# A change to a kernel

A Trainium2 kernel in raw Bass. Each change is traced through the code before it is run; then its result is given, and at the end why.

## The inputs

From the reference program:

~~~python
kernel_name = 'mk_conv_preact_d2_conv_nchw1024_r4_b82f04'
~~~

The reference program's inputs, by name, type and shape:

~~~text
x: float32 [16, 256, 16, 16]
L0_conv_cheb: float32 [3, 256, 256]
L0_conv_Theta: float32 [3, 16, 16]
L0_conv_W1: float32 [16]
L0_conv_W2: float32 [16, 16]
L0_conv_W3: float32 [16]
L0_conv_b_s: float32 [1, 256, 256]
L0_conv_V_s: float32 [256, 256]
L0_conv_U1: float32 [256]
L0_conv_U2: float32 [16, 256]
L0_conv_U3: float32 [16]
L0_conv_b_e: float32 [1, 16, 16]
L0_conv_V_e: float32 [16, 16]
L0_conv_tw: float32 [16, 16, 1, 3]
L0_conv_tb: float32 [16]
L0_conv_rw: float32 [16, 16]
L0_conv_rb: float32 [16]
L0_conv_gamma: float32 [16]
L0_conv_beta: float32 [16]
L1_conv_gate_w: float32 [8, 256]
L1_conv_w1: float32 [8, 256, 256]
L1_conv_w2: float32 [8, 256, 256]
L1_conv_w3: float32 [8, 256, 256]
~~~

## The kernel

This version passes the check below. Parts that the changes do not touch are left out, as marked.

~~~python
from contextlib import ExitStack
import concourse.bass as bass
from concourse import mybir
F32 = mybir.dt.float32
I32 = mybir.dt.int32
BF16 = mybir.dt.bfloat16
ALU = mybir.AluOpType
ACT = mybir.ActivationFunctionType
AX = mybir.AxisListType.X
P = 128
B, N, F, T = 16, 256, 16, 16
C = N // P
FT = F * T
TH = P // F
# ... lines 15 to 22 stand in the diff
CAP = TOKENS + P
ROW = N + 2
TILES = 2 * TOKENS // P + E
EPS = 1e-5
BITS = E.bit_length() - 1
AHEAD = 6
START = 2
ID, TRI, ONE, GRP = 0, P, 2 * P, 3 * P
BLK = 4 * P
DSC = BLK + TH + 4
EBASE = DSC + E
TIDX = EBASE + E
PCOL = TIDX + TILES
REP = PCOL + 1
NCONST = REP + FT
SIZES = dict(theta=K * 16, rw=16, tw=3 * 16, w2=T, w3=1, tb=16, rb=16, gamma=T, beta=T,
             u3=F, uu=C * 48, gate=C * E, vet=T, bet=T, w1=1)
COL, NSMALL = {}, 0
# ... lines 41 to 47 left out
class Steps:
    def __init__(self, eng, sem, turn, per_turn):
        self.eng, self.sem, self.base, self.per, self.n = eng, sem, turn * per_turn, per_turn, 0
    def __call__(self, ins):
        ins.then_inc(self.sem, 1)
        self.n += 1
        self.eng.wait_ge(self.sem, self.base + self.n)
    def then(self, ins):
        ins.then_inc(self.sem, 1)
        self.n += 1
        yield
        self.eng.wait_ge(self.sem, self.base + self.n)
    def close(self):
        assert self.n == self.per, (self.n, self.per)
def weave(*chains, along=()):
    chains = list(chains)
    while chains:
        for chain in tuple(chains):
            if next(chain, chains) is chains:
                chains.remove(chain)
        for chain in along:
            next(chain, None)
# ... lines 70 to 77 left out
def build(nc, x, consts, small, cheb, vst, bst, w13t, w2t, xrows, yrows, out):
    with ExitStack() as ctx:
        def sb(name, shape, dt=F32):
            return ctx.enter_context(nc.sbuf_tensor(name, [P] + shape, dt))
        def sem(name):
            return ctx.enter_context(nc.semaphore(name))
        bank = [ctx.enter_context(nc.psum_tensor(f"bank{i}", [P, 512], F32)) for i in range(8)]
        cst = sb("cst", [NCONST])
        sml = sb("sml", [NSMALL])
        xs = sb("xs", [B, C, FT])
# ... lines 88 to 95 left out
        thetabd = sb("thetabd", [K, TH, 16])
        rwbd = sb("rwbd", [TH, 16])
        convm = sb("convm", [H, BAND])
        convt = sb("convt", [2, BAND])
        negb = sb("negb", [16])
        tri = sb("tri", [P], BF16)
        one = sb("one", [P], BF16)
# ... lines 103 to 108 left out
        A = work[:, zs:zs + As].rearrange("p (b c k n) -> p b c k n", b=2, c=C, k=K)
        y = work[:, zs + As:].rearrange("p (b c n) -> p b c n", b=2, c=C)
        xn = work[:, 0:xs1].rearrange("p (b c n) -> p b c n", b=GB, c=C)
        uq = work[:, xs1:xs1 + GB * FT].rearrange("p (j f) -> p j f", f=F)
        st6 = sb("st6", [GB * C, 6])
        mv = sb("mv", [GB * C, 2])
        gd = sb("gd", [4, GB * C])
        gr = sb("gr", [2, GB * C])
        ca = sb("ca", [2, GB, T])
# ... lines 118 to 121 left out
        gh = sb("gh", [B, H, 48])
# ... lines 123 to 159 left out
        def over_xT(*shape):
            size = 1
            for d in shape:
# ... lines 163 to 165 left out
            names = " ".join("abcd"[:len(shape)])
            return a.rearrange(f"p ({names}) -> p {names}", **dict(zip(names.split(), shape)))
# ... lines 168 to 173 left out
        dn = over_xT(2, 4, 1)
        used[0] = 0
        yy = over_xT(4, 2, TT, N)
        ym = over_xT(4, TT, N)
# ... lines 178 to 190 stand in the diff
                 "b_y b_cen b_sq b_var b_dn b_x1 b_st b_g1 b_q b_g2 b_nb b_xn b_tk b_tkc b_gt b_gtc b_lg "
                 "b_sh b_ex b_M b_pf b_slot b_sc b_gb b_xb").split()
        s = {n: sem(n) for n in names}
        v_ln = sem("v_ln"); v_gn = sem("v_gn"); v_rt = sem("v_rt"); v_rt2 = sem("v_rt2"); v_rt3 = sem("v_rt3"); v_lq = sem("v_lq"); v_gq = sem("v_gq")
        p_x1 = sem("p_x1"); v_mx = sem("v_mx")
        sc_done = [sem("sc_done0"), sem("sc_done1")]
        v_tb = sem("v_tb"); tables = sem("tables"); fill_rows = sem("fill_rows"); fill_ready = sem("fill_ready"); fill_done = sem("fill_done")
        d_ym = sem("d_ym"); c_ld = [sem("c_ld0"), sem("c_ld1")]; c_in = sem("c_in"); c_tr = sem("c_tr"); c_xc = sem("c_xc"); c_up = sem("c_up")
        c_gl = sem("c_gl"); c_h = sem("c_h"); c_ht = sem("c_ht"); c_hc = sem("c_hc"); c_dn = sem("c_dn"); c_y = sem("c_y"); c_dd = sem("c_dd")
        c_de = sem("c_de"); c_di = sem("c_di")
        c_st = [sem(f"c_st{i}") for i in range(4)]; c_out = sem("c_out")
        d_ld = [sem(f"d_ld{i}") for i in range(4)]; d_in = sem("d_in"); d_s = sem("d_s"); d_tr = sem("d_tr")
        d_o = sem("d_o"); d_st = [sem("d_st0"), sem("d_st1")]
        cs = lambda a, n: cst[:, a:a + n]
        sm = lambda name: sml[:, COL[name]:COL[name] + SIZES[name]]
        ident = cs(ID, P)
        blk = cs(BLK + 2, TH)
        x_v = x.rearrange("b (c p) f t -> p b c (f t)", p=P)
        out_v = out.rearrange("b (c p) f t -> p b c (f t)", p=P)
        y_v = yrows[0:2 * TOKENS, :].rearrange("(w b k p) n -> p w b k n", w=2, b=B, k=TT)
        def fill_behind(eng, experts):
            for e in experts:
                r = eng.value_load(filli[0:1, e:e + 1], min_val=e * CAP, max_val=e * CAP + TOKENS)
                eng.dma_start(xrows[bass.ds(r, P), :], fill[:]).then_inc(fill_done, 16)
        block = ctx.enter_context(nc.Block())
        @block.sync
# ... lines 217 to 230 stand in the diff
            for dst, src in ((w13, w13t), (w2, w2t)):
                sp.dma_start(dst[:], src).then_inc(ld_m, 16)
            sp.wait_ge(fill_ready, 1)
            sp.dma_start(xrows[E * CAP:E * CAP + P, :], fill[:]).then_inc(fill_done, 16)
            sp.wait_ge(fill_rows, 1)
            fill_behind(sp, range(E // 2))
            sp.wait_ge(tables, 1)
            sp.wait_ge(fill_done, 16 * (E + 1))
            for q in range(2):
                sp.wait_ge(sc_done[q], 16 * 2 * TT * (B // 2))
            def load_tile(t, q):
                r = sp.value_load(itab[0:1, 1, bass.ds(t, 1)], min_val=0, max_val=E * CAP)
                sp.dma_start(xt[:, q], xrows[bass.ds(r, P), :]).then_inc(c_ld[q], 16)
            load_tile(0, 0)
            load_tile(1, 1)
            with sp.Fori(0, TILES // 2 - 1) as i:
                for q in range(2):
                    sp.wait_ge(c_ld[q], 16 * (i + 1))
                    sp.sem_inc(c_in, 1)
                    sp.wait_ge(c_tr, 2 * i + (q + 1))
                    sp.wait_ge(c_de, 2 * i + (q + 1))
                    load_tile(2 * i + (q + 2), q)
            for q in range(2):
                sp.wait_ge(c_ld[q], 16 * (TILES // 2))
                sp.sem_inc(c_in, 1)
            for q in range(4):
                sp.wait_ge(c_st[q], 16 * (TILES // 4))
            def load_d(b, q):
                sp.dma_start(yy[:, q, 0], y_v[:, 0, b]).then_inc(d_ld[q], 16)
                sp.dma_start(yy[:, q, 1], y_v[:, 1, b]).then_inc(d_ld[q], 16)
            def landed(q, pairs):
                sp.wait_ge(d_ld[q], 32 * pairs)
                sp.sem_inc(d_in, 1)
# ... lines 264 to 267 left out
            with sp.Fori(0, B // 4 - 1) as i:
                for q in range(4):
                    landed((q + 2) % 4, i + (1 if q < 2 else 2))
                    sp.wait_ge(d_s, 4 * i + (q + 1 + START))
                    load_d(4 * i + (q + 4), q)
            landed(2, B // 4)
            landed(3, B // 4)
        @block.tensor
        def _(pe):
            mm = nc.tensor.matmul
            for n in "b_gh b_pr b_L b_tr b_z b_main b_conv b_g1 b_g2 b_tk b_gt b_lg b_pf".split():
# ... lines 279 to 285 stand in the diff
            def norm_var(g):
                pe.wait_ge(a_q, g + 1)
                mm(bank[0][:, 0:GB * C], cs(GRP, P), gd[:, 2], start=True, stop=True).then_inc(a_var, 1)
            def turn_x(g, j):
                pe.wait_ge(a_xnv, GB * g + (j + 1))
                pe.wait_ge(a_xna, GB * g + (j + 1))
                pe.wait_ge(a_xT, GB * g + (j + 1))
                for h in range(H):
                    for c in range(C):
                        last = nc.tensor.transpose(bank[1 + j % 2][:, (h * C + c) * P:(h * C + c + 1) * P],
# ... lines 296 to 308 stand in the diff
                last.then_inc(a_pr, 1)
            def temporal_logits(g):
                pe.wait_ge(a_th, g + 1)
                pe.nop(nofuse=True)
                mm(bank[5][0:T, 0:GB * T], sml[0:T, COL["vet"]:COL["vet"] + T],
                   eb[0:T, 1].rearrange("p b t -> p (b t)"), start=True, stop=True).then_inc(a_er, 1)
            def turn_attention(g):
                pe.wait_ge(a_et, g + 1)
                pe.nop(nofuse=True)
                for j in range(GB):
                    last = mm(bank[6][0:T, j * (T + 1):(j + 1) * (T + 1)], eb[0:T, 0, j], i16w1[0:T, :],
                              start=True, stop=True)
                last.then_inc(a_ej, 1)
            def spread(g):
                pe.wait_ge(a_ec, g + 1)
                for h in range(H):
                    last = mm(bank[7][:, h * GB * (T + 1):(h + 1) * GB * (T + 1)],
                              cst[0:T, REP + h * P:REP + (h + 1) * P], ej[0:T].rearrange("p b t -> p (b t)"),
                              start=True, stop=True)
# ... lines 328 to 355 stand in the diff
                    pe.wait_ge(s["b_tkc"], done(b - 5))
                pe.wait_ge(s["b_gb"], done(b))
                for h in range(H):
                    last = mm(bank[0][0:48, 0:N], ghb[:, p, h], xT[:, b, h], start=(h == 0), stop=(h == H - 1))
                last.then_inc(s["b_gh"], 1)
            def product(b, p):
                pe.wait_ge(s["b_lr"], done(b))
                pe.wait_ge(s["b_exp"], done(b - 1))
                for c in range(C):
                    last = mm(bank[1][:, c * N:(c + 1) * N], lr[0:T, p, N + c * P:N + (c + 1) * P],
                              lr[0:T, p, 0:N], start=True, stop=True)
                last.then_inc(s["b_pr"], 1)
            def logits(b, p):
                pe.wait_ge(s["b_th"], done(b))
                for c in range(C):
                    for j in range(C):
                        last = mm(bank[1][:, c * N:(c + 1) * N], vs[:, j, c * P:(c + 1) * P], sg[:, p, j],
                                  start=(j == 0), stop=(j == C - 1))
                last.then_inc(s["b_L"], 1)
            def turn_softmax(b, p):
                pe.wait_ge(s["b_pn"], done(b))
                pe.wait_ge(s["b_A"], done(b - 1))
                if not isinstance(b, int) or b >= 4:
                    pe.wait_ge(s["b_sh"], done(b - 4))
                for m in range(C):
                    for n in range(C):
                        last = nc.tensor.transpose(bank[3][:, m * N + n * P:m * N + (n + 1) * P],
                                                   pn[:, n, m * P:(m + 1) * P], ident)
                last.then_inc(s["b_tr"], 1)
            def features(b, p, c):
                pe.wait_ge(s["b_xb"], done(b))
                for h in range(H):
                    pe.wait_ge(s["b_zc"], (b * 4 + (c * H + h)) + (START - 1))
                    mm(bank[4 + h][:, 0:K * P], xTb[:, p, h, c * P:(c + 1) * P],
                       thetabd[:].rearrange("p k t o -> p (k t o)"), start=True, stop=True).then_inc(s["b_z"], 1)
            def graph(b, p, h, c):
# ... lines 392 to 395 left out
                for k in range(K):
                    last = mm(bank[6][:, h * N:(h + 1) * N], z[:, p, c, k, h], A[:, p, c, k],
                              start=(c == 0 and k == 0), stop=(c == C - 1 and k == K - 1))
                if h == H - 1 and c == C - 1:
                    last.then_inc(s["b_main"], 1)
            def conv(b, p):
                pe.wait_ge(s["b_relu"], done(b))
                pe.wait_ge(s["b_y"], done(b - 1))
                for c in range(C):
# ... lines 405 to 409 left out
                    for h in range(H):
                        a = h * (FT - BAND)
                        last = mm(o[:, a:a + BAND], sgT[:, h, c * P:(c + 1) * P], convm[:, h],
# ... lines 413 to 418 left out
            def gn_var(b, p):
                pe.wait_ge(s["b_q"], done(b))
                mm(bank[2][:, 0:C], cs(GRP, P), gd2[:, 2], start=True, stop=True).then_inc(s["b_g2"], 1)
            def tokens(b, p):
                pe.wait_ge(s["b_xn"], done(b))
                pe.wait_ge(s["b_lr"], done(min(b + 4, B - 1) if isinstance(b, int) else b + 4))
                pe.wait_ge(s["b_A"], done(min(b + 3, B - 1) if isinstance(b, int) else b + 3))
                for c in range(C):
                    last = mm(bank[3][0:E, 0:FT], sm("gate")[:, c * E:(c + 1) * E], xn2[:, c], start=(c == 0),
                              stop=(c == C - 1))
                last.then_inc(s["b_gt"], 1)
                for k in range(TT):
                    for c in range(C):
                        last = nc.tensor.transpose(bank[0][:, k * N + c * P:k * N + (c + 1) * P],
                                                   xn2[:, c, k * P:(k + 1) * P], ident)
                last.then_inc(s["b_tk"], 1)
            def turn_logits(b, p):
                pe.wait_ge(s["b_gtc"], done(b))
                pe.nop(nofuse=True)
                for k in range(TT):
                    last = nc.tensor.transpose(bank[3][:, FT + k * E:FT + (k + 1) * E], lgT[0:E, k * P:(k + 1) * P],
                                               cst[0:E, ID:ID + E])
                last.then_inc(s["b_lg"], 1)
            def prefix(b, p):
                pe.wait_ge(s["b_nb"], done(min(b + 1, B - 1) if isinstance(b, int) else b + 1))
# ... lines 444 to 448 left out
                mm(bank[2][:, 80:80 + E], one[:], mb[:, 1], start=False, stop=True).then_inc(s["b_pf"], 1)
            def turn(i, q, ahead2, ahead1, now, back1, back2, back3):
# ... lines 451 to 475 left out
                if back3:
                    prefix(i - 3, 1 - q)
                if back2:
# ... lines 479 to 484 stand in the diff
            pe.wait_ge(ld_m, 32)
            pe.wait_ge(tables, 1)
            def transpose_rows(t, q):
                pe.wait_ge(c_in, t + 1)
                pe.wait_ge(c_xc, t + START - 1)
                for c in range(C):
                    last = nc.tensor.transpose(bank[q][:, c * P:(c + 1) * P], xt[:, q, c * P:(c + 1) * P], ident)
                last.then_inc(c_tr, 1)
            def experts(t, n):
                v = pe.value_load(itab[0:1, 0, bass.ds(t, 1)], min_val=0, max_val=E ** AHEAD - 1)
                return [(v >> (BITS * k)) & (E - 1) for k in range(n)]
            def up(t, q, e):
                pe.wait_ge(c_xc, t + (1 + START))
                pe.wait_ge(c_h, t + START - 1)
                for c in range(C):
                    last = mm(bank[2 + q][:, :], xc[:, q, c], w13[:, e, c].rearrange("p w n -> p (w n)"),
                              start=(c == 0), stop=(c == C - 1))
                last.then_inc(c_up, 1)
            def turn_hidden(t, q):
                pe.wait_ge(c_h, t + (1 + START))
                pe.wait_ge(c_hc, t + START - 1)
                for f in range(C):
                    last = nc.tensor.transpose(bank[6 + q][:, f * P:(f + 1) * P], hh[:, q, f], ident)
                last.then_inc(c_ht, 1)
            def down(t, q, e):
                pe.wait_ge(c_hc, t + (1 + START))
                pe.wait_ge(c_y, t + START - 1)
                for f in range(C):
                    last = mm(bank[4 + q][:, 0:N], hT[:, q, f], w2[:, e, f], start=(f == 0), stop=(f == C - 1))
                last.then_inc(c_dn, 1)
# ... lines 515 to 527 left out
            with pe.Fori(0, TILES // 4 - 1) as i:
# ... lines 529 to 537 left out
            with pe.Fori(0, B // 2) as i:
                for q in range(2):
# ... lines 540 to 542 left out
                    for c in range(C):
                        for k in range(TT):
                            last = nc.tensor.transpose(bank[6 + q][:, c * FT + k * P:c * FT + (k + 1) * P],
                                                       ys[:, q, k, c * P:(c + 1) * P], ident)
                    last.then_inc(d_tr, 1)
        @block.scalar
        def _(act):
            for n in "b_lr b_th b_exp b_relu b_sq b_xn b_ex b_zc b_xb b_tkc b_gtc b_pn".split():
# ... lines 551 to 565 stand in the diff
            def temporal_tanh(g):
                act.wait_ge(a_pb, g + 1)
                nc.scalar.activation(eb[0:T, 1], eb[0:T, 0], ACT.Tanh, scale=0.5).then_inc(a_th, 1)
# ... lines 569 to 587 stand in the diff
                nc.scalar.copy(lr[0:T, p, 0:N], bank[0][0:T, 0:N])
                nc.scalar.copy(lr[0:T, p, N:2 * N], bank[0][32:32 + T, 0:N]).then_inc(s["b_lr"], 1)
            def fetch_xT(b, p):
                act.wait_ge(s["b_conv"], done(b - 2))
                nc.scalar.copy(xTb[:, p], xT[:, b]).then_inc(s["b_xb"], 1)
            def copy_tokens(b, p):
# ... lines 594 to 597 left out
                nc.scalar.copy(xtok[:, p, :, 0:N], bank[0][:, :].rearrange("p (k n) -> p k n", k=TT)
                               ).then_inc(s["b_tkc"], 1)
            def tanh(b, p):
                act.wait_ge(s["b_bs"], done(b))
                nc.scalar.activation(sg[:, p], sg[:, p], ACT.Tanh, scale=0.5).then_inc(s["b_th"], 1)
            def exps(b, p):
                act.wait_ge(s["b_max"], done(b))
                for c in range(C):
                    ins = nc.scalar.activation(pe_[:, c], bank[1][:, c * N:(c + 1) * N], ACT.Exp,
                                               bias=nmx[:, p, 1, c:c + 1], scale=0.5,
                                               accum_out=es2[:, p, 0, c:c + 1])
                ins.then_inc(s["b_exp"], 1)
            def scale(b, p):
                act.wait_ge(s["b_rec"], done(b))
                act.wait_ge(s["b_tr"], done(b - 1))
                for c in range(C):
                    ins = nc.scalar.mul(pn[:, c], pe_[:, c], es2[:, p, 1, c:c + 1])
                ins.then_inc(s["b_pn"], 1)
            def copy_features(b, p, c):
                for h in range(H):
                    act.wait_ge(s["b_z"], (b * 4 + (c * H + h + 1)) + START)
# ... lines 619 to 629 left out
            def normalise(b, p):
                act.wait_ge(s["b_nb"], done(b))
                act.wait_ge(s["b_tk"], done(b - 1))
                for c in range(C):
                    ins = nc.scalar.activation(xn2[:, c], xs[:, b, c], ACT.Identity, bias=gr2[:, 1, c:c + 1],
                                               scale=gr2[:, 0, c:c + 1])
                ins.then_inc(s["b_xn"], 1)
# ... lines 637 to 697 left out
            def weigh_first(b):
# ... lines 699 to 701 left out
                for k in range(TT):
                    ins = nc.scalar.mul(ym[:, b % 4, k], yy[:, b % 4, 0, k], wts[:, b, 0, k:k + 1])
                ins.then_inc(d_ym, 1)
# ... lines 705 to 713 left out
            store(B - 2, 0)
            store(B - 1, 1)
            for q in range(2):
                act.wait_ge(d_st[q], 16 * (B // 2))
        @block.gpsimd
        def _(pool):
            for n in "b_x1 b_sc".split():
                pool.sem_inc(s[n], START)
            pool.sem_inc(c_out, 4)
            nc.gpsimd.memset(gh[:], 0.0).then_inc(wkp, 1)
            nc.gpsimd.memset(cnt[:], 0.0).then_inc(wkp, 1)
            nc.gpsimd.memset(fill[:], 0.0).then_inc(wkp, 1)
            pool.wait_ge(ld_c, 32)
            pool.wait_ge(wkp, 3)
            nc.gpsimd.tensor_scalar(fill[:, N:N + 1], cs(PCOL, 1), float(TOKENS), None, ALU.add).then_inc(wkp, 1)
            nc.gpsimd.tensor_scalar(fill[:, N + 1:N + 2], cs(PCOL, 1), 0.0, -1.0, ALU.mult, ALU.add).then_inc(wkp, 1)
            for k in range(TT):
                ins = nc.gpsimd.tensor_scalar(tok[:, k:k + 1], cs(PCOL, 1), float(k * P), None, ALU.add)
                ins.then_inc(wkp, 1)
# ... lines 733 to 738 stand in the diff
                over = lambda a: a.rearrange("p (u t) -> p u t", u=1).to_broadcast([P, C * 16, T])
                flat = lambda a: a.rearrange("p c (o t) -> p (c o) t", t=T)
                step(nc.gpsimd.tensor_tensor(flat(yg[:]), flat(y[:, p]), over(sm("gamma")), ALU.mult))
                step(nc.gpsimd.tensor_tensor(flat(yg[:]), flat(yg[:]), over(sm("beta")), ALU.add))
                step.close()
                nc.gpsimd.tensor_tensor(xs[:, b], xs[:, b], yg[:], ALU.add).then_inc(s["b_x1"], 1)
            def scatter(b, q):
# ... lines 746 to 748 left out
                for w in range(2):
                    for k in range(TT):
                        pool.indirect_dma_start(
                            xrows, bass.IndirectOffsetOnAxis(ap=slot[:, q, w, k:k + 1], axis=0),
                            xtok[:, q, k], None).then_inc(sc_done[q], 16)
            def landed(q, b):
                pool.wait_ge(sc_done[q], (b + (2 - q)) * (16 * TT))
                pool.sem_inc(s["b_sc"], 1)
            def turn(i, q, ahead2, ahead1, now, back1, back2, back3):
                if not isinstance(i, int) or i >= 4:
# ... lines 759 to 763 left out
            pool.wait_ge(a_gh, GROUPS)
            schedule(pool, turn)
            landed((B - 1) % 2, B - 1)
            pool.sem_inc(c_di, 4)
            def put_rows(t, q):
# ... lines 769 to 774 left out
                pool.indirect_dma_start(yrows, bass.IndirectOffsetOnAxis(ap=dest[:, q], axis=0),
# ... lines 776 to 779 left out
            with pool.Fori(0, TILES // 4 - 1) as i:
                for q in range(4):
                    put_rows(4 * i + (q + 3), (q + 3) % 4)
                    pool.wait_ge(c_st[q], 16 * (i + 1))
                    pool.sem_inc(c_out, 1)
            put_rows(TILES - 1, 3)
            for q in range(4):
                pool.wait_ge(c_st[q], 16 * (TILES // 4))
        @block.vector
        def _(dve):
# ... lines 790 to 825 stand in the diff
                yield from step.then(V.tensor_scalar(guess.bitcast(I32), bits, -1.0, MAGIC, ALU.mult, ALU.add))
                for last in (False, False, True):
                    yield from step.then(V.tensor_tensor(v[:, 2], v[:, 0], guess, ALU.mult))
                    yield from step.then(V.scalar_tensor_tensor(out=v[:, 3], in0=v[:, 2], scalar=-0.5, in1=guess, op0=ALU.mult,
                                                op1=ALU.mult))
                    if last:
# ... lines 832 to 837 left out
            def run(chain):
                for _ in chain:
                    pass
            GC = GB * C
            mask = mk[0:48].rearrange("p (u f) -> p u f", u=1).to_broadcast([48, 2 * T, F])
# ... lines 843 to 858 stand in the diff
                V.tensor_copy(gd[:, 1], bank[0][:, 0:GC])
                yield from step.then(V.tensor_tensor(gd[:, 0], mv[:, :, 0], bank[0][:, 0:GC], ALU.subtract))
                yield from step.then(V.tensor_tensor(gd[:, 0], gd[:, 0], gd[:, 0], ALU.mult))
# ... lines 862 to 867 stand in the diff
                                                            op0=ALU.mult, op1=ALU.mult))
                step.close()
# ... lines 870 to 889 stand in the diff
                bet = sml[0:T, COL["bet"]:COL["bet"] + T].rearrange("p (u t) -> p u t", u=1).to_broadcast([T, GB, T])
                e5 = bank[5][0:T, 0:GB * T].rearrange("p (b t) -> p b t", b=GB)
                V.tensor_tensor(eb[0:T, 0], e5, bet, ALU.add).then_inc(a_pb, 1)
                yield
                dve.wait_ge(a_er, g + 1)
                yield from step.then(V.tensor_reduce(es[0:T, 0], e5, AX, ALU.max))
                V.tensor_tensor(eb[0:T, 0], e5, wide(es[0:T, 0]), ALU.subtract).then_inc(a_es, 1)
                yield
                dve.wait_ge(a_ex, g + 1)
                yield from step.then(V.tensor_reduce(es[0:T, 1], eb[0:T, 2], AX, ALU.add))
                yield from step.then(V.reciprocal(es[0:T, 2], es[0:T, 1]))
                V.tensor_tensor(eb[0:T, 0], eb[0:T, 2], wide(es[0:T, 2]), ALU.mult).then_inc(a_et, 1)
                yield
                dve.wait_ge(a_ej, g + 1)
                V.tensor_copy(ej[0:T].rearrange("p b t -> p (b t)"), bank[6][0:T, 0:GB * (T + 1)]).then_inc(a_ec, 1)
                yield
# ... lines 906 to 937 stand in the diff
            def add_bs(b, p):
                dve.wait_ge(s["b_pr"], done(b))
                dve.wait_ge(s["b_L"], done(b - 2))
# ... lines 941 to 943 left out
            def row_max(b, p):
                dve.wait_ge(s["b_L"], done(b))
                step = Steps(dve, v_mx, b, 1)
                yield from step.then(V.tensor_reduce(nmx[:, p, 0], bank[1][:, :].rearrange("p (c n) -> p c n", c=C),
                                                     AX, ALU.max))
                step.close()
# ... lines 950 to 955 left out
            def weigh(b, p):
                dve.wait_ge(s["b_tr"], done(b))
                dve.wait_ge(s["b_main"], done(b - 2))
                for c in range(C):
                    p3 = bank[3][:, c * N:(c + 1) * N].rearrange("p (u n) -> p u n", u=1).to_broadcast([P, K, N])
                    ins = V.tensor_tensor(A[:, p, c], p3, chebs[:, c], ALU.mult)
                    if c == C - 1:
                        ins.then_inc(s["b_A"], 1)
# ... lines 964 to 966 left out
            def ln_a(b, p):
# ... lines 968 to 972 left out
                for c in range(C):
                    ins = V.tensor_tensor(y[:, p, c].rearrange("p (o t) -> p t o", t=T),
                                          bank[7][:, c * FT:(c + 1) * FT].rearrange("p (t o) -> p t o", o=16), nb, ALU.max)
                ins.then_inc(s["b_y"], 1)
# ... lines 977 to 982 left out
                dve.sem_inc(s["b_cen"], 1)
# ... lines 984 to 1005 left out
            def gn_stats(b, p, step):
# ... lines 1007 to 1011 left out
                for c in range(C):
                    ins = V.bn_aggr(mv2[:, c], st62[:, c])
# ... lines 1014 to 1069 left out
            def route_c(b, p):
# ... lines 1071 to 1083 left out
                dve.sem_inc(s["b_slot"], 1)
            def turn(i, q, ahead2, ahead1, now, back1, back2, back3):
# ... lines 1086 to 1122 left out
                    fetch_mix(i + 2, q)
                weave(centre())
                weave(router(route_a), statistics())
                variance = layer_norm()
# ... lines 1127 to 1132 stand in the diff
            step(V.tensor_tensor(fillf[:], cnt[:], cs(EBASE, E), ALU.add))
            step(V.tensor_copy(filli[:], fillf[:]))
            dve.sem_inc(fill_rows, 1)
            step(V.tensor_scalar(nt[:, 0], cnt[:], float(P - 1), None, ALU.add))
# ... lines 1137 to 1139 left out
            step(V.tensor_tensor_scan(nt[:, 2], cst[:, ONE:ONE + E], nt[:, 1], 0.0, ALU.mult, ALU.add))
            tl = lambda a: a.rearrange("p (u e) -> p u e", u=1).to_broadcast([P, TILES, E])
            ti = cs(TIDX, TILES)
            step(V.tensor_tensor(ge[:, 0], tl(nt[:, 2]), ti.rearrange("p (t u) -> p t u", u=1).to_broadcast([P, TILES, E]),
                                 ALU.is_le))
            step(V.tensor_reduce(tb3[:, 0], ge[:, 0], AX, ALU.add))
            step(V.tensor_tensor(ge[:, 1], ge[:, 0], tl(nt[:, 1]), ALU.mult))
            step(V.tensor_reduce(tb3[:, 1], ge[:, 1], AX, ALU.add))
# ... lines 1148 to 1162 left out
            dve.sem_inc(tables, 1)
            dve.sem_inc(c_xc, START)
            dve.sem_inc(c_h, START)
            def copy_x(t, q):
                dve.wait_ge(c_tr, t + 1)
                dve.wait_ge(c_up, t + START - 1)
                V.tensor_copy(xc[:, q].rearrange("p c k -> p (c k)"), bank[q][:, 0:C * P]).then_inc(c_xc, 1)
                dve.wait_ge(c_di, t + 1)
                V.tensor_scalar(dn[:, 0, t % 4], xt[:, q, N + 1:N + 2], tb3[:, 0, bass.ds(t, 1)], float(TOKENS),
                                ALU.not_equal, ALU.mult).then_inc(c_dd, 1)
                dve.wait_ge(c_dd, t + 1)
                V.tensor_tensor(dn[:, 1, t % 4], dn[:, 0, t % 4], xt[:, q, N:N + 1], ALU.add).then_inc(c_de, 1)
# ... lines 1175 to 1188 left out
            dve.sem_inc(d_o, START)
            dve.sem_inc(d_s, START)
            def combine(b, q):
                dve.wait_ge(d_in, b + 1)
                dve.wait_ge(d_ym, b + 1)
                for k in range(TT):
                    ins = V.scalar_tensor_tensor(out=ys[:, q, k], in0=yy[:, b % 4, 1, k], scalar=wts[:, b, 1, k:k + 1],
# ... lines 1196 to 1229 left out
def kernel(**inputs):
# ... lines 1231 to 1252 left out
    uu = np.zeros((C, P, 48), np.float32)
# ... lines 1254 to 1273 left out
~~~

## The check

Each version is built for the chip and then run in the instruction-level simulator with its race detector on. The run must end, and the outputs must be finite and agree with the reference within bounds. A version can fail by a data race, a semaphore race, a deadlock, NaN or inf, wrong values, a read of memory that it has not written, or a refusal by the build. The simulator fills memory that was never written with NaN and refuses most reads of bytes that still belong to an earlier tile.

## Change 1, to the kernel above

~~~diff
--- before.py
+++ after.py
@@ -15,8 +15,10 @@
 H = FT // P
 K = 3
 BAND = (TH + 1) * F
-GB = 4
+GB = 8
 GROUPS = B // GB
+LOADS = 4
+PAIRS = GB // 2
 E = 8
 TT = FT // P
 TOKENS = B * FT
@@ -178,13 +180,12 @@
         ys = over_xT(2, TT, N)
         oo = over_xT(2, C, FT)
         ld_c = sem("ld_c"); ld_w = sem("ld_w"); ld_m = sem("ld_m")
-        ld_x = [sem(f"ld_x{i}") for i in range(2)]
-        x_in = sem("x_in")
-        wk = sem("wk"); wkp = sem("wkp"); consts_ready = sem("consts_ready"); zeros_ready = sem("zeros_ready")
+        ld_x = [sem(f"ld_x{i}") for i in range(LOADS)]
+        wkp = sem("wkp"); consts_ready = sem("consts_ready"); zeros_ready = sem("zeros_ready")
         a_v = sem("a_v"); a_hv = sem("a_hv"); a_w = sem("a_w")
         a_stat = sem("a_stat"); a_mean = sem("a_mean"); a_q = sem("a_q"); a_var = sem("a_var"); a_nb = sem("a_nb")
         a_xnv = sem("a_xnv"); a_xna = sem("a_xna"); a_tr = sem("a_tr"); a_xT = sem("a_xT"); a_uq = sem("a_uq")
-        a_ca = sem("a_ca"); a_pr = sem("a_pr"); a_pb = sem("a_pb"); a_th = sem("a_th")
+        a_um = sem("a_um"); a_ca = sem("a_ca"); a_pr = sem("a_pr"); a_pb = sem("a_pb"); a_th = sem("a_th")
         a_er = sem("a_er"); a_es = sem("a_es"); a_ex = sem("a_ex"); a_et = sem("a_et"); a_ej = sem("a_ej")
         a_ec = sem("a_ec"); a_rep = sem("a_rep"); a_gh = sem("a_gh")
         names = ("b_gh b_lr b_pr b_bs b_th b_L b_max b_exp b_rec b_pn b_tr b_A b_z b_zc b_main b_relu b_conv "
@@ -217,14 +218,9 @@
         def _(sp):
             sp.dma_start(cst[:], consts).then_inc(ld_c, 16)
             sp.dma_start(sml[:], small).then_inc(ld_c, 16)
-            for g in range(GROUPS):
-                if g >= 2:
-                    sp.wait_ge(ld_x[g % 2], 16 * (g // 2))
-                    sp.sem_inc(x_in, 1)
-                sp.dma_start(xs[:, g * GB:(g + 1) * GB], x_v[:, g * GB:(g + 1) * GB]).then_inc(ld_x[g % 2], 16)
-            for g in range(GROUPS - 2, GROUPS):
-                sp.wait_ge(ld_x[g % 2], 16 * (g // 2 + 1))
-                sp.sem_inc(x_in, 1)
+            n = B // LOADS
+            for g in range(LOADS):
+                sp.dma_start(xs[:, g * n:(g + 1) * n], x_v[:, g * n:(g + 1) * n]).then_inc(ld_x[g], 16)
             sp.dma_start(chebs[:], cheb).then_inc(ld_w, 16)
             sp.dma_start(vs[:], vst).then_inc(ld_w, 16)
             sp.dma_start(bs[:], bst).then_inc(ld_w, 16)
@@ -279,7 +275,7 @@
                 pe.sem_inc(s[n], START)
             for c in (a_tr, c_up, c_dn, c_ht):
                 pe.sem_inc(c, START)
-            pe.wait_ge(consts_ready, 1)
+            pe.wait_ge(ld_c, 32)
             def norm_mean(g):
                 pe.wait_ge(a_stat, g + 1)
                 mm(bank[0][:, 0:GB * C], cs(GRP, P), mv[:, :, 0], start=True, stop=True).then_inc(a_mean, 1)
@@ -296,13 +292,20 @@
                                                    xn[:, j, c, h * P:(h + 1) * P], ident)
                 last.then_inc(a_tr, 1)
             def through_u(g, jj):
-                pe.wait_ge(a_ca, g + START)
+                u = PAIRS * g + jj
+                if u >= 2:
+                    pe.wait_ge(a_um, u - 1)
                 for c in range(C):
-                    last = mm(bank[3 + jj][0:48, :], sm("uu")[:, c * 48:(c + 1) * 48], xn[:, 2 * jj:2 * jj + 2, c],
+                    last = mm(bank[3 + jj % 2][0:48, :], sm("uu")[:, c * 48:(c + 1) * 48], xn[:, 2 * jj:2 * jj + 2, c],
                               start=(c == 0), stop=(c == C - 1))
                 last.then_inc(a_uq, 1)
+            def pair(g, jj):
+                turn_x(g, 2 * jj)
+                turn_x(g, 2 * jj + 1)
+                through_u(g, jj)
             def temporal_product(g):
-                pe.wait_ge(a_ca, g + (1 + START))
+                pe.wait_ge(a_ca, g + 1)
+                pe.wait_ge(a_es, g)
                 pe.nop(nofuse=True)
                 for j in range(GB):
                     last = mm(bank[5][0:T, j * T:(j + 1) * T], ca[0:T, 0, j], ca[0:T, 1, j], start=True, stop=True)
@@ -328,28 +331,24 @@
                 last.then_inc(a_rep, 1)
             norm_mean(0)
             norm_var(0)
-            for j in range(GB):
-                turn_x(0, j)
-            with pe.Fori(0, GROUPS - 1) as g:
-                through_u(g, 0)
-                norm_mean(g + 1)
-                through_u(g, 1)
-                norm_var(g + 1)
-                temporal_product(g)
-                turn_x(g + 1, 0)
-                temporal_logits(g)
-                turn_x(g + 1, 1)
-                turn_x(g + 1, 2)
-                turn_attention(g)
-                turn_x(g + 1, 3)
-                spread(g)
-            g = GROUPS - 1
-            through_u(g, 0)
-            through_u(g, 1)
-            temporal_product(g)
-            temporal_logits(g)
-            turn_attention(g)
-            spread(g)
+            for jj in range(PAIRS):
+                pair(0, jj)
+            norm_mean(1)
+            norm_var(1)
+            temporal_product(0)
+            pair(1, 0)
+            temporal_logits(0)
+            pair(1, 1)
+            turn_attention(0)
+            turn_x(1, 4)
+            turn_x(1, 5)
+            spread(0)
+            through_u(1, 2)
+            pair(1, 3)
+            temporal_product(1)
+            temporal_logits(1)
+            turn_attention(1)
+            spread(1)
             def mix(b, p):
                 pe.wait_ge(s["b_lr"], done(b - 1))
                 if not isinstance(b, int) or b >= 5:
@@ -479,6 +478,7 @@
                     tokens(i - 2, q)
                 if back2:
                     turn_logits(i - 2, q)
+            pe.wait_ge(consts_ready, 1)
             pe.wait_ge(ld_w, 48)
             pe.wait_ge(a_gh, GROUPS)
             schedule(pe, turn)
@@ -551,15 +551,16 @@
                 act.sem_inc(s[n], START)
             act.sem_inc(a_xT, START)
             nc.scalar.preload_act_table(ACT.Exp)
-            def normalise_x(g):
-                act.wait_ge(a_nb, g + 1)
-                if not isinstance(g, int):
-                    act.wait_ge(a_uq, 2 * g)
-                for j in range(GB):
-                    nc.scalar.activation(
-                        xn[:, j, 1].rearrange("p (t f) -> p f t", f=F),
-                        xs[:, GB * g + j, 1].rearrange("p (f t) -> p f t", t=T), ACT.Identity,
-                        bias=gr[:, 1, j * C + 1:j * C + 2], scale=gr[:, 0, j * C + 1:j * C + 2]).then_inc(a_xna, 1)
+            def normalise_x(g, j):
+                if j == 0:
+                    act.wait_ge(a_nb, g + 1)
+                if g:
+                    act.wait_ge(a_tr, GB * (g - 1) + (j + 1 + START))
+                    act.wait_ge(a_uq, PAIRS * (g - 1) + (j // 2 + 1))
+                nc.scalar.activation(
+                    xn[:, j, 1].rearrange("p (t f) -> p f t", f=F),
+                    xs[:, GB * g + j, 1].rearrange("p (f t) -> p f t", t=T), ACT.Identity,
+                    bias=gr[:, 1, j * C + 1:j * C + 2], scale=gr[:, 0, j * C + 1:j * C + 2]).then_inc(a_xna, 1)
             def copy_x(g, j):
                 act.wait_ge(a_tr, GB * g + (j + 1 + START))
                 nc.scalar.copy(xT[:, GB * g + j].rearrange("p h n -> p (h n)"), bank[1 + j % 2][:, :]).then_inc(a_xT, 1)
@@ -569,19 +570,20 @@
             def temporal_exp(g):
                 act.wait_ge(a_es, g + 1)
                 nc.scalar.activation(eb[0:T, 2], eb[0:T, 0], ACT.Exp, scale=0.5).then_inc(a_ex, 1)
-            normalise_x(0)
-            for j in range(GB):
-                copy_x(0, j)
-            with act.Fori(0, GROUPS - 1) as g:
-                normalise_x(g + 1)
-                temporal_tanh(g)
-                copy_x(g + 1, 0)
-                copy_x(g + 1, 1)
-                temporal_exp(g)
-                copy_x(g + 1, 2)
-                copy_x(g + 1, 3)
-            temporal_tanh(GROUPS - 1)
-            temporal_exp(GROUPS - 1)
+            def normalise_and_copy(g, first, end):
+                for j in range(first, end):
+                    if j < GB:
+                        normalise_x(g, j)
+                    if j >= 2:
+                        copy_x(g, j - 2)
+            normalise_and_copy(0, 0, GB + 2)
+            normalise_and_copy(1, 0, 4)
+            temporal_tanh(0)
+            normalise_and_copy(1, 4, 6)
+            temporal_exp(0)
+            normalise_and_copy(1, 6, GB + 2)
+            temporal_tanh(1)
+            temporal_exp(1)
             def copy_mix(b, p):
                 act.wait_ge(s["b_gh"], done(b))
                 act.wait_ge(s["b_pr"], done(b - 2))
@@ -733,6 +735,33 @@
             pool.wait_ge(wkp, 5 + TT)
             pool.sem_inc(fill_ready, 1)
             pool.sem_inc(zeros_ready, 1)
+            G = nc.gpsimd
+            blk3 = lambda n: blk.rearrange("p (t u) -> p t u", u=1).to_broadcast([P, TH, n])
+            over_t = lambda a: a.rearrange("p (u n) -> p u n", u=1).to_broadcast([P, TH, a.shape[1]])
+            step = Steps(pool, wkp, 1, 5 + TT)
+            step.per = H * 3 + K + 5
+            for k in range(K):
+                G.tensor_tensor(thetabd[:, k], over_t(sm("theta")[:, k * 16:(k + 1) * 16]), blk3(16), ALU.mult
+                                ).then_inc(wkp, 1)
+            G.tensor_tensor(rwbd[:], over_t(sm("rw")), blk3(16), ALU.mult).then_inc(wkp, 1)
+            G.tensor_copy(tri[:], cs(TRI, P)).then_inc(wkp, 1)
+            G.tensor_copy(one[:], cs(ONE, P)).then_inc(wkp, 1)
+            step.n = K + 3
+            step(G.tensor_tensor(negb[:], sm("tb"), sm("rb"), ALU.add))
+            step(G.tensor_scalar(negb[:], negb[:], -1.0, None, ALU.mult))
+            for h in range(H):
+                def band(out_, dt):
+                    q = BLK + dt + (1 - h)
+                    on = cst[:, q:q + TH + 1].rearrange("p (t u) -> p t u", u=1).to_broadcast([P, TH + 1, 16])
+                    w = sm("tw")[:, dt * 16:(dt + 1) * 16].rearrange("p (u n) -> p u n", u=1).to_broadcast([P, TH + 1, 16])
+                    return G.tensor_tensor(out_.rearrange("p (t o) -> p t o", o=16), w, on, ALU.mult)
+                band(convm[:, h], 0)
+                band(convt[:, 0], 1)
+                step(band(convt[:, 1], 2))
+                step(G.tensor_tensor(convm[:, h], convm[:, h], convt[:, 0], ALU.add))
+                step(G.tensor_tensor(convm[:, h], convm[:, h], convt[:, 1], ALU.add))
+            step.close()
+            pool.sem_inc(consts_ready, 1)
             def ln_out(b, p):
                 pool.wait_ge(s["b_dn"], done(b))
                 step = Steps(pool, p_x1, b, 2)
@@ -790,36 +819,11 @@
             V = nc.vector
             for n in "b_gb b_bs b_max b_rec b_A b_y b_cen b_var b_dn b_st b_q b_nb b_sh b_M b_slot".split():
                 dve.sem_inc(s[n], START)
-            dve.sem_inc(a_ca, START)
             dve.wait_ge(ld_c, 32)
-            blk3 = lambda n: blk.rearrange("p (t u) -> p t u", u=1).to_broadcast([P, TH, n])
-            over_t = lambda a: a.rearrange("p (u n) -> p u n", u=1).to_broadcast([P, TH, a.shape[1]])
-            for k in range(K):
-                V.tensor_tensor(thetabd[:, k], over_t(sm("theta")[:, k * 16:(k + 1) * 16]), blk3(16), ALU.mult)
-            V.tensor_tensor(rwbd[:], over_t(sm("rw")), blk3(16), ALU.mult)
-            V.tensor_copy(tri[:], cs(TRI, P))
-            V.tensor_copy(one[:], cs(ONE, P))
             V.tensor_copy(mk[0:32], sml[0:32, COL["u3"]:COL["u3"] + F])
             V.tensor_copy(mk[32:48], cst[32:48, ID + 32:ID + 48])
             V.tensor_copy(i16w1[0:T, 0:T], cst[0:T, ID:ID + T])
             V.tensor_copy(i16w1[0:T, T:T + 1], sml[0:T, COL["w1"]:COL["w1"] + 1])
-            step = Steps(dve, wk, 0, H * 4 + 2)
-            step(V.tensor_tensor(negb[:], sm("tb"), sm("rb"), ALU.add))
-            step(V.tensor_scalar(negb[:], negb[:], -1.0, None, ALU.mult))
-            for h in range(H):
-                def band(out_, dt):
-                    q = BLK + dt + (1 - h)
-                    on = cst[:, q:q + TH + 1].rearrange("p (t u) -> p t u", u=1).to_broadcast([P, TH + 1, 16])
-                    w = sm("tw")[:, dt * 16:(dt + 1) * 16].rearrange("p (u n) -> p u n", u=1).to_broadcast([P, TH + 1, 16])
-                    return V.tensor_tensor(out_.rearrange("p (t o) -> p t o", o=16), w, on, ALU.mult)
-                band(convm[:, h], 0)
-                step(band(convt[:, 0], 1))
-                step(V.tensor_tensor(convm[:, h], convm[:, h], convt[:, 0], ALU.add))
-                step(band(convt[:, 1], 2))
-                step(V.tensor_tensor(convm[:, h], convm[:, h], convt[:, 1], ALU.add))
-            step.close()
-            dve.sem_inc(consts_ready, 1)
-            dve.wait_ge(zeros_ready, 1)
             def reciprocal_root(step, v, out_):
                 bits, guess = v[:, 1].bitcast(I32), out_
                 yield from step.then(V.tensor_scalar(bits, v[:, 0].bitcast(I32), 1, None, ALU.arith_shift_right))
@@ -843,16 +847,19 @@
             wide = lambda a: a.rearrange("p (b u) -> p b u", u=1).to_broadcast([T, GB, T])
             def stats(g):
                 step = Steps(dve, a_w, g, 1)
-                dve.wait_ge(x_in, g + 1)
-                for j in range(GC - 1):
-                    V.bn_stats(st6[:, j], xs[:, GB * g + j // C, j % C])
-                    yield
-                yield from step.then(V.bn_stats(st6[:, GC - 1], xs[:, GB * g + GB - 1, C - 1]))
+                for j in range(GC):
+                    if j % 8 == 0:
+                        dve.wait_ge(ld_x[(GC * g + j) // 8], 16)
+                    ins = V.bn_stats(st6[:, j], xs[:, GB * g + j // C, j % C])
+                    if j < GC - 1:
+                        yield
+                yield from step.then(ins)
                 step.close()
                 dve.nop(nofuse=True)
                 for j in range(GC):
                     ins = V.bn_aggr(mv[:, j], st6[:, j])
                 ins.then_inc(a_stat, 1)
+                yield
             def norm(g):
                 step = Steps(dve, a_hv, g, 16)
                 dve.wait_ge(a_mean, g + 1)
@@ -862,6 +869,8 @@
                 V.tensor_tensor(gd[:, 2], gd[:, 0], mv[:, :, 1], ALU.add).then_inc(a_q, 1)
                 yield
                 dve.wait_ge(a_var, g + 1)
+                if g:
+                    dve.wait_ge(a_xna, GB * g)
                 yield from step.then(V.tensor_scalar(vq[:, 0, 0:GC], bank[0][:, 0:GC], EPS, None, ALU.add))
                 yield from reciprocal_root(step, vq[:, :, 0:GC], gr[:, 0])
                 yield from step.then(V.scalar_tensor_tensor(out=gr[:, 1], in0=gd[:, 1], scalar=-1.0, in1=gr[:, 0],
@@ -870,20 +879,31 @@
                 dve.sem_inc(a_nb, 1)
             def normalise_x(g):
                 for j in range(GB):
+                    if g:
+                        dve.wait_ge(a_tr, GB * (g - 1) + (j + 1 + START))
+                        dve.wait_ge(a_uq, PAIRS * (g - 1) + (j // 2 + 1))
                     V.tensor_scalar(xn[:, j, 0].rearrange("p (t f) -> p f t", f=F),
                                     xs[:, GB * g + j, 0].rearrange("p (f t) -> p f t", t=T),
                                     gr[:, 0, j * C:j * C + 1], gr[:, 1, j * C:j * C + 1], ALU.mult, ALU.add
                                     ).then_inc(a_xnv, 1)
+                    yield
             def factors(g, step):
-                for jj in range(GB // 2):
-                    dve.wait_ge(a_uq, 2 * g + (jj + 1))
-                    yield from step.then(V.tensor_tensor(uq[0:48, jj * 2 * T:(jj + 1) * 2 * T],
-                                                         bank[3 + jj][0:48, :].rearrange("p (j f) -> p j f", f=F),
-                                                         mask, ALU.mult))
                 flat = lambda a: a.rearrange("p b t -> p (b t)")
-                V.tensor_reduce(flat(ca[0:T, 0]), uq[0:T], AX, ALU.add)
-                yield
-                V.tensor_reduce(flat(ca[0:T, 1]), uq[32:32 + T], AX, ALU.add).then_inc(a_ca, 1)
+                half = GB // 2
+                for jj in range(PAIRS):
+                    dve.wait_ge(a_uq, PAIRS * g + (jj + 1))
+                    V.tensor_tensor(uq[0:48, jj * 2 * T:(jj + 1) * 2 * T],
+                                    bank[3 + jj % 2][0:48, :].rearrange("p (j f) -> p j f", f=F),
+                                    mask, ALU.mult).then_inc(a_um, 1)
+                    yield
+                    if jj % 2 == 1:
+                        w = jj // 2
+                        dve.wait_ge(a_um, PAIRS * g + (jj + 1))
+                        if g and w == 0:
+                            dve.wait_ge(a_pr, g)
+                        yield from step.then(V.tensor_reduce(flat(ca[0:48, 0, w * half:(w + 1) * half]),
+                                                             uq[0:48, w * half * T:(w + 1) * half * T], AX, ALU.add))
+                V.tensor_copy(flat(ca[0:T, 1]), flat(ca[32:32 + T, 0])).then_inc(a_ca, 1)
                 yield
             def attend(g, step):
                 dve.wait_ge(a_pr, g + 1)
@@ -906,32 +926,28 @@
                 dve.wait_ge(a_rep, g + 1)
                 for h in range(H):
                     r7 = bank[7][:, h * GB * (T + 1):(h + 1) * GB * (T + 1)].rearrange("p (b t) -> p b t", b=GB)
-                    gg = gh[:, bass.ds(GB * g, GB), h]
+                    gg = gh[:, GB * g:GB * (g + 1), h]
                     yield from step.then(V.tensor_copy(es[:, 3], r7[:, :, T]))
                     V.tensor_tensor(gg[:, :, 0:T], sm("w2").rearrange("p (u t) -> p u t", u=1).to_broadcast([P, GB, T]),
                                     es[:, 3].rearrange("p (b u) -> p b u", u=1).to_broadcast([P, GB, T]), ALU.mult)
                     yield from step.then(V.tensor_scalar(gg[:, :, 32:32 + T], r7[:, :, 0:T], sm("w3"), None, ALU.mult))
                 step.close()
                 dve.sem_inc(a_gh, 1)
-            def group(g, norm_next, stats_after):
-                step = Steps(dve, a_v, g, 9)
-                if norm_next:
-                    weave(norm(g + 1), factors(g, step))
-                    normalise_x(g + 1)
-                else:
-                    run(factors(g, step))
-                if stats_after:
-                    weave(attend(g, step), stats(g + 2))
-                else:
-                    run(attend(g, step))
+            steps = [Steps(dve, a_v, g, 9) for g in range(GROUPS)]
+            second = stats(1)
             run(stats(0))
-            run(norm(0))
-            normalise_x(0)
-            run(stats(1))
-            with dve.Fori(0, GROUPS - 2) as g:
-                group(g, True, True)
-            group(GROUPS - 2, True, False)
-            group(GROUPS - 1, False, False)
+            weave(norm(0), along=(second,))
+            run(normalise_x(0))
+            weave(factors(0, steps[0]), along=(second,))
+            run(second)
+            run(norm(1))
+            dve.wait_ge(zeros_ready, 1)
+            first = attend(0, steps[0])
+            weave(normalise_x(1), along=(first,))
+            later = factors(1, steps[1])
+            weave(first, along=(later,))
+            run(later)
+            run(attend(1, steps[1]))
             def fetch_mix(b, p):
                 dve.wait_ge(s["b_gh"], done(b - 2))
                 V.tensor_copy(ghb[:, p], gh[:, b]).then_inc(s["b_gb"], 1)
@@ -1127,6 +1143,7 @@
                 weave(attention(), along=(variance, choice))
                 weave(variance, group_norm(), matrices(), choice)
                 weave(router(route_c))
+            dve.wait_ge(consts_ready, 1)
             dve.wait_ge(ld_w, 48)
             schedule(dve, turn)
             step = Steps(dve, v_tb, 0, 21)
~~~

### Trace

1. Hunks in order.
- Constants: GB 4→8, so GROUPS=2, GC=16. New LOADS=4 and PAIRS=4.
- Semaphores: `x_in` and `wk` go, `ld_x` becomes four, `a_um` is new.
- sync: four unguarded loads of `xs`, one semaphore each.
- tensor start: waits `ld_c` 32 instead of `consts_ready`; `through_u` alternates banks 3/4 behind `a_um`; `temporal_product` also waits `a_es`; the loop is unrolled; `consts_ready` is waited before the mixing phase.
- scalar: per-tile `normalise_x`, interleaved with `copy_x`.
- gpsimd: builds thetabd, rwbd, tri, one, negb, convm, convt on `wkp`.
- vector: that work is removed; `stats`, `norm`, `normalise_x`, `factors` and the schedule change; `consts_ready` is waited before the later phase.

2. Shapes with GB=8. Bank 0 takes 16 columns. Bank 5 takes 8·16=128, bank 6 8·17=136, bank 7 2·136=272. `through_u` writes 2·256=512 columns, one full bank. All fit. `xn` needs 8·2·256=4096 elements and `uq` 2048, so 6144 of `work`. `A` takes 2·2·3·256=3072, `y` 1024, and z (indexed p,c,k,h over 128) 3072, so 7168. The definitions of `xs1`, `vq`, `eb` and `es` are left out; the small tensors grow by a few hundred floats.

3. Loads. In `stats`, `ld_x[(GC*g+j)//8]`: g=0 waits index 0 at j=0 and 1 at j=8; g=1 waits 2 and 3. Each load carries 4 batches, which is 8 (b,c) pairs. Each semaphore belongs to one DMA and is waited at 16, so partial completions cannot mix. Scalar reads `xs` only after `a_nb`, which follows those waits.

4. Pool constants. Before the block `wkp` = 3+2+2 = 7, and base = 1·(5+2) = 7. Unwaited increments: 3 thetabd, rwbd, tri, one = 6, matching `step.n = K + 3`. The negb write then waits 14, reached only when all 14 increments are in. Next comes 15, then three per h up to 21. n = 6+2+6 = 14 and per = 2·3+3+5 = 14, so `close` holds.
Can the convm add read bands that carry no increment? The third band is on the same in-order Q7 queue and its completion is waited. Each core handles its own 16 partitions of each elementwise instruction (Trainium skill, GPSIMD Engine Reference), and producer and consumer use the same partitions. For h=1, convt is rewritten after both reads were waited. All operands are SBUF, so Pool may take them.

5. Removed `consts_ready` on tensor. The first phase reads cst and sml (`ld_c` 32), and `i16w1`, written by vector long before `a_et`. thetabd, rwbd, tri, one and convm are used after the new `consts_ready` wait. Vector also waits for it before `schedule`. `zeros_ready` now precedes `attend(0)`, the first writer of `gh`.

6. First rounds on vector. `stats(1)` yields 15 + 1 + 1 = 17 times. norm(0) has 16 steps and the `a_q` yield, also 17. Can `bn_aggr` of group 1 overwrite `mv` too early? It is issued in round 17, while gd is built from `mv` in rounds 1–3, and tensor's read of `mv` ended before `a_mean`. Likewise `norm_mean(1)` needs `a_stat` 2, after norm(0)'s last read of bank 0. `st6` is rewritten only after `a_mean` 1, which follows `bn_aggr` of group 0.

7. Group 0, tensor and scalar. `turn_x(0,j)` waits `a_xT` ≥ j+1 with START 2, so copy j−2 is done: bank 1+j%2 is free. Scalar issues n0, n1, n2, copy0, n3, copy1, ..., so turn_x(0,2) gets xna 3 and xT 3. `through_u`: u=0 and 1 are free, u=2 waits `a_um` 1, u=3 waits 2, u=4 (bank 3 again) waits 3: each is the mask of u−2. Factors(0) supplies these without needing anything later from tensor.

8. norm(1) waits `a_mean` 2 and `a_xna` 8. Tensor reaches norm_mean(1) after pair(0,3), which needs `a_um` 2, issued in factors(0). Scalar's eight group-0 normalisations need turn_x(0,5) at most. `gr` is overwritten only after `a_xna` 8. Vector's own reads of gr were issued earlier on its FIFO, and the gr write follows waited steps. No cycle.

9. Overwriting xn. Both engines wait `a_tr` ≥ j+3 and `a_uq` ≥ j//2+1 for g=1: initial 2 plus transpose j, and the product of its pair. Correct.

10. Deadlock search in the weave of normalise_x(1) and attend(0). Round 1: tile 0, then `a_pr` 1, available since temporal_product(0) precedes pair(1,0). Round 2: tile 1, then `a_er` 1. Tensor needs pair(1,0) (xnv 10, present) and tanh(0); scalar reaches tanh after copy(1,1), fed by turn_x(1,1). Round 4: tile 3, then `a_ex` 1. Scalar needs copies (1,2) and (1,3), so turn_x(1,3) wants xnv 12, just issued. Round 7: `a_ej` needs `a_et` from round 6. Round 8: `a_rep` needs turn_x(1,4), (1,5): xnv 14 and copy(1,3), all present. It runs on.

11. `a_v` is shared by steps[0] and steps[1]. Can factors(1) add to it while attend(0) still counts? factors(0) uses 2 steps. Attend's eighth resume makes the total 6, the ninth (round 9, where normalise_x is exhausted) 7. Next weave: R1 total 8, plus mask 0; R2 total 9, plus mask 1; R3 attend waits 9 and closes, and only then does `later` issue its reduce, count 10. Base 9+1 = 10 agrees. The per count is 2+3+4 = 9.

12. factors. Masks jj=0,1 fill uq columns 0:64, `a_um` is waited at 4g+2, and the reduce covers 0:64 over 48 partitions. Rows 16–31 come from matmul columns of `uu`, which starts as zeros, and u3 data, so they are written. `ca[0:T,1]` is copied from rows 32–47 of ca after the waited second reduce. It has one input, so no two-quadrant rule applies. `ca` rewriting waits `a_pr` 1. R3 onward: jj=2 waits `a_uq` 7; through_u(1,2) sits behind spread(0) and `a_um` 5, both met. u=7 waits `a_um` 6, met.

13. Bank 5: temporal_product(1) waits `a_es` 1, placed after both reads of the logits. Banks 6 and 7 for group 1 wait `a_et` 2 and `a_ec` 2, after attend(0)'s copies out. The later phase starts at `a_gh` 2, which follows exp(1), after all xT copies on scalar. `ca` no longer needs START, since the wait is now g+1.

14. Weighing. No race, cycle or miscount was found. The riskiest access is the shared `a_v` in the last weave, closed by `self.eng.wait_ge(self.sem, self.base + self.n)` at 9 in attend(0) before factors(1) increments. The residual doubt is in unseen sizes (`vq`, `work`) and the unincremented Pool bands. The forecast is a pass.

Verdict before the run: it passes the check (chance of passing: 86 in 100).

### Result

The version passed the check. It also gave the right result on a Trainium2 chip.

## Why change 1 passed

A near version deadlocked:

~~~text
DeadlockException: Deadlock detected!
simulate(): machine quiescent with 33 timeline(s) still parked — deadlock:
  core 0 I-1787: parked on SemWait { wait: SyncWait { sync_type: semaphore, id: 120, ant_name: Some("a_tr"), wait_mode: sem_ge_imm, wait_value: Some(17), wait_reg: None }, receive_overhead_ns: 8 }
  core 0 I-2509: parked on SemWait { wait: SyncWait { sync_type: semaphore, id: 135, ant_name: Some("a_gh"), wait_mode: sem_ge_imm, wait_value: Some(2), wait_reg: None }, receive_overhead_ns: 8 }
[cut]
~~~

From that version to this one:

~~~diff
--- before.py
+++ after.py
@@ -341,6 +341,8 @@
             pair(1, 1)
             turn_attention(0)
-            pair(1, 2)
+            turn_x(1, 4)
+            turn_x(1, 5)
             spread(0)
+            through_u(1, 2)
             pair(1, 3)
             temporal_product(1)
@@ -846,5 +848,4 @@
             def stats(g):
                 step = Steps(dve, a_w, g, 1)
-                per = GC * LOADS // GROUPS // 4
                 for j in range(GC):
                     if j % 8 == 0:
@@ -941,4 +942,5 @@
             run(second)
             run(norm(1))
+            dve.wait_ge(zeros_ready, 1)
             first = attend(0, steps[0])
             weave(normalise_x(1), along=(first,))
@@ -946,5 +948,4 @@
             weave(first, along=(later,))
             run(later)
-            dve.wait_ge(zeros_ready, 1)
             run(attend(1, steps[1]))
             def fetch_mix(b, p):
~~~

The tightest place is the tensor queue around `spread(0)`. `through_u(1, 2)` has u = 6 and waits for `a_um` 5. That count is the first mask of `factors(1)`, which vector issues only in `weave(first, along=(later,))`. The earlier `weave(normalise_x(1), along=(first,))` resumes `attend(0)` nine times, and the eighth resume waits for `a_rep` 1, raised by `spread(0)`.

With `turn_x(1, 4)`, `turn_x(1, 5)`, then `spread(0)`, tensor needs at most `a_xnv` 14, `a_xna` 14 and `a_xT` 14 for the two transposes and `a_ec` 1 for `spread(0)`, which the seventh resume of `attend(0)` raises. Vector passes the wait, issues the mask, and `through_u(1, 2)` follows.

The near version had `pair(1, 2)` before `spread(0)`. Tensor then waited for `a_um` 5 while vector waited for `a_rep` 1. The printed message fits. `a_tr` 17 is likely scalar's `copy_x(1, 6)`, since 8 + 6 + 1 + 2 = 17, and `turn_x(1, 6)` stood behind the blocked product. `a_gh` 2 is a wait for both groups. The two waits that close the cycle are not in the printed part, so that pair comes from the code. The rule also comes from the code: each engine's waits run in its program order.

The near version also placed `zeros_ready` after `attend(0)`. What that alone would do is not run.

The trace in hindsight. The forecast was right. Step 10 decided it, placing only `turn_x(1,4)` and `turn_x(1,5)` before `a_rep`; step 12 put `through_u(1,2)` behind `spread(0)` and `a_um` 5. Step 14 nevertheless named the shared `a_v` count as the riskiest place; its numbers (9, then 10) recount correctly.

Step 8's bound "need turn_x(0,5) at most" holds but is loose by one: the eighth normalisation comes after `copy_x(0, 4)` and before `copy_x(0, 5)`, so it needs `turn_x(0,4)`. Step 5 is false in calling `attend(0)` "the first writer of `gh`": gpsimd's `memset(gh[:], 0.0)` writes it first; `attend(0)` is vector's first writer.

Step 2's sizes of `work` and its parts rested on left-out lines. The pass settles them, and the unincremented Pool bands, for the simulator; the chip gave the right result too.

To carry over. When a PSUM bank's reuse gains a wait such as `a_um` inside an unrolled schedule, find where the other engine issues that increment and check that no wait before it depends on work queued behind the new wait.
